# A change to a kernel

A Trainium2 kernel in Tile. Each change is traced through the code before it is run; then its result is given, and at the end why.

## The inputs

From the reference program:

~~~python
kernel_name = 'mk_conv_seq_d4_conv_nhwc256_5b2b37'
~~~

The reference program's inputs, by name, type and shape:

~~~text
x: float32 [4, 64, 256, 256]
L0_conv_z: float32 [1, 256, 33]
L0_conv_Xw1: float32 [33, 64]
L0_conv_Xb1: float32 [64]
L0_conv_Xw2: float32 [64, 64]
L0_conv_Xb2: float32 [64]
L0_conv_Xw3: float32 [64, 64]
L0_conv_Xb3: float32 [64]
L0_conv_Xwo: float32 [64, 64]
L0_conv_Xfreq: float32 [1, 64]
L0_conv_Yw1: float32 [33, 64]
L0_conv_Yb1: float32 [64]
L0_conv_Yw2: float32 [64, 64]
L0_conv_Yb2: float32 [64]
L0_conv_Yw3: float32 [64, 64]
L0_conv_Yb3: float32 [64]
L0_conv_Ywo: float32 [64, 64]
L0_conv_Yfreq: float32 [1, 64]
L0_conv_bias: float32 [64]
L1_conv_v: float32 [2, 1, 1, 256, 256]
L1_conv_conv_w: float32 [2, 64, 64]
L1_conv_tau: float32 [2, 1, 1, 256, 256]
L2_conv_z: float32 [1, 256, 33]
L2_conv_Xw1: float32 [33, 64]
L2_conv_Xb1: float32 [64]
L2_conv_Xw2: float32 [64, 64]
L2_conv_Xb2: float32 [64]
L2_conv_Xw3: float32 [64, 64]
L2_conv_Xb3: float32 [64]
L2_conv_Xwo: float32 [64, 64]
L2_conv_Xfreq: float32 [1, 64]
L2_conv_Yw1: float32 [33, 64]
L2_conv_Yb1: float32 [64]
L2_conv_Yw2: float32 [64, 64]
L2_conv_Yb2: float32 [64]
L2_conv_Yw3: float32 [64, 64]
L2_conv_Yb3: float32 [64]
L2_conv_Ywo: float32 [64, 64]
L2_conv_Yfreq: float32 [1, 64]
L2_conv_bias: float32 [64]
L3_conv_z: float32 [1, 256, 33]
L3_conv_Xw1: float32 [33, 64]
L3_conv_Xb1: float32 [64]
L3_conv_Xw2: float32 [64, 64]
L3_conv_Xb2: float32 [64]
L3_conv_Xw3: float32 [64, 64]
L3_conv_Xb3: float32 [64]
L3_conv_Xwo: float32 [64, 64]
L3_conv_Xfreq: float32 [1, 64]
L3_conv_Yw1: float32 [33, 64]
L3_conv_Yb1: float32 [64]
L3_conv_Yw2: float32 [64, 64]
L3_conv_Yb2: float32 [64]
L3_conv_Yw3: float32 [64, 64]
L3_conv_Yb3: float32 [64]
L3_conv_Ywo: float32 [64, 64]
L3_conv_Yfreq: float32 [1, 64]
L3_conv_bias: float32 [64]
~~~

## The kernel

This version passes the check below.

~~~python
import math
from contextlib import ExitStack
import numpy as np
import concourse.bass as bass
import concourse.tile as tile
from concourse import mybir
from concourse._compat import with_exitstack
F32 = mybir.dt.float32
AF = mybir.ActivationFunctionType
ALU = mybir.AluOpType
PSUM = bass.MemoryType.PSUM
DRAM = bass.MemoryType.DRAM
P = 128
B, C, N = 4, 64, 256
ROW = 64
BLOCKS = N // ROW
HALF = N // 2
EMB, ORDER = 33, 64
CONV = ("L0_conv_", "L2_conv_", "L3_conv_")
NL = len(CONV)
PERIOD = N + ROW
ITEMS = 3
SPAN = ITEMS * PERIOD
REPEATS = 12
SHARED = 16
COPIES = 2 * REPEATS * ITEMS
FIRST = 4
APART = 10
GROUPS = 2
NB = B // GROUPS
CI = 4 // NB
M = CI * NB
PAD = 128
ROUNDS = C // CI
HALVES = 2 * ROUNDS
STEPS = C
FULL = 2
A_PIECES = 2 * BLOCKS + 2
C_PIECES = 4 * BLOCKS + 2
AHEAD = 3
SHRINK = (1, 2, 3, 5, 6, 10, 11, 12, 14, 15)
SHRINK_FIRST = (8, 9, 10, 11, 12, 13, 14, 15, 16, 17)
W = 2 * N
PAIR = 2 * 2 * ROUNDS * NB * W + NB * W
IMAGES = (GROUPS, NB, ROUNDS, CI, BLOCKS, ROW, N)
TO_ROUNDS = (0, 2, 1, 5, 3, 4, 6)
INV_2PI = float(np.float32(1.0 / (2.0 * math.pi)))
ROUND = 12582912.0
C1 = 6.28125
C2 = float(np.float32(round((2.0 * math.pi - C1) * 2**21) / 2**21))
C3 = float(np.float32(2.0 * math.pi - C1 - C2))
PI = float(np.nextafter(np.float32(math.pi), np.float32(0.0)))
@with_exitstack
def conv_haar_kernel(
    ctx: ExitStack, tc: tile.TileContext, x, zT, w1, wbd, cols, wo, decay, wo_first, decay_first, bias, forward, inverse, pack, v, tau, per_level, v_rows, out
):
    nc = tc.nc
    ctx.enter_context(tc.manual_schedule())
    const = ctx.enter_context(tc.tile_pool(name="const", bufs=1))
    dram = ctx.enter_context(tc.tile_pool(name="dram", bufs=1, space=DRAM))
    def coefficients(name):
        return dram.tile([CI, STEPS // 2, PAIR], F32, tag=name, name=name)
    coef = [coefficients(f"coef{g}") for g in range(GROUPS)]
    mixed = [coefficients(f"mixed{g}") for g in range(GROUPS)]
    unshrunk = coefficients("unshrunk")
    thresholds = dram.tile([STEPS, 2, SHARED, 2 * W + PAD], F32, tag="thresholds", name="thresholds")
    filt = [dram.tile([ROUNDS, 2, REPEATS, ITEMS, PERIOD], F32, tag=f"filt{l}", name=f"filt{l}") for l in range(NL)]
    def pool(name, bufs, stack=ctx, **kw):
        return stack.enter_context(tc.tile_pool(name=name, bufs=bufs, reuse_waits="tile", **kw))
    ac = pool("ac", 2)
    acps = pool("acps", 4, space=PSUM)
    def big(tag, name, bufs):
        return ac.tile([P, 2 * M, N], F32, tag=tag, name=name, bufs=bufs)
    def blocks(images):
        return images.rearrange("p (i k) j -> p i k j", i=2)
    rings = [acps]
    asked = [0]
    def banks(name):
        ring = rings[asked[0] % len(rings)]
        asked[0] += 1
        return [ring.tile([P, 2, N], F32, tag="ps", name=f"{name}_{r}") for r in range(2)]
    def load_x(t):
        grp, r = divmod(t, ROUNDS)
        xs = big("in", f"x_{t}", 3)
        n = CI if grp == 0 else 2 * M
        for k in range(0, 2 * M, n):
            at = x[grp, r, :, k * N : (k + n) * N]
            nc.sync.dma_start(xs[:, k : k + n].rearrange("p n k -> p (n k)"), at)
        return xs
    def load_toeplitz(l, t):
        both = ac.tile([P, SPAN - ROW], F32, tag="toep", name=f"toep{l}_{t}", bufs=4)
        for r in range(2):
            for g in range(2):
                start = filt[l].offset + ((t % ROUNDS * 2 + r) * REPEATS + g) * SPAN - g * ROW // 2
                src = bass.AP(filt[l].tensor, start, [[SPAN - 4, 8], [SPAN - 1, 4], [1, SPAN - ROW]])
                at = r * ROW + g * ROW // 2
                nc.sync.dma_start(both[at : at + ROW // 2], src)
        return both
    early = ctx.enter_context(ExitStack())
    mp = early.enter_context(tc.tile_pool(name="mlp", bufs=1))
    mps = early.enter_context(tc.tile_pool(name="mlp_ps", bufs=2, space=PSUM))
    rings += [acps, pool("wide", 2, early, space=PSUM)]
    def constant(name, src, shape):
        t = mp.tile(shape, F32, tag=name, name=f"{name}_sb")
        nc.sync.dma_start(t, src)
        return t
    z_sb = constant("z", zT, [EMB, NL, N])
    w1_sb = constant("w1", w1, [EMB, NL, P])
    cols_sb = constant("cols", cols, [P, NL, 4])
    wbd_sb = [constant("wbd0", wbd[:, 0], [P, 2, P])]
    wo_first_sb = constant("wo_first", wo_first, [P, FIRST, COPIES])
    decay_first_sb = constant("decay_first", decay_first, [COPIES, FIRST, N])
    decay_sb = constant("decay", decay, [HALVES, ITEMS, N])
    wo_sb = constant("wo", wo, [P, NL, ITEMS, HALVES])
    def network(ls):
        n = len(ls)
        halves = 2 if ls == [0] else 1
        width = N // halves
        st = {}
        def part(name, c):
            return mp.tile([P, n, width], F32, tag=f"{name}{n}_{c}", name=f"{name}{ls[0]}_{c}", bufs=1)
        def columns(c):
            return slice(c * width, (c + 1) * width)
        def product(d, c):
            ps = st["ps", c] = mps.tile([P, n, width], F32, tag="ps", name=f"mlp_ps{ls[0]}{d}{c}")
            for e, l in enumerate(ls):
                if d == 0:
                    w, data = w1_sb[:, l, :], z_sb[:, l, columns(c)]
                else:
                    w, data = wbd_sb[l][:, d - 1, :], st["h"][:, e, columns(c)]
                nc.tensor.matmul(ps[:, e, :], w, data, start=True, stop=True)
        def shift(d, c):
            u, k, ps = part("u", c), part("k", c), st["ps", c]
            for e, l in enumerate(ls):
                nc.vector.tensor_scalar(
                    u[:, e, :], ps[:, e, :], cols_sb[:, l, d : d + 1], cols_sb[:, l, 3:4], ALU.add, ALU.mult
                )
            st["u", c], st["k", c] = u, k
        def reduce(step, c):
            u, k = st["u", c], st["k", c]
            if step == 0:
                nc.vector.tensor_scalar(k, u, INV_2PI, ROUND, ALU.mult, ALU.add)
            elif step == 1:
                nc.vector.tensor_scalar(k, k, ROUND, None, ALU.subtract)
            elif step < 5:
                nc.vector.scalar_tensor_tensor(u, k, -(C1, C2, C3)[step - 2], u, ALU.mult, ALU.add)
            else:
                nc.vector.tensor_scalar(u, u, PI, -PI, ALU.min, ALU.max)
        def sine(c):
            if c == 0:
                st["next"] = mp.tile([P, n, N], F32, tag=f"h{n}", name=f"h{ls[0]}", bufs=2)
            nc.scalar.activation(st["next"][:, :, columns(c)], st["u", c], AF.Sin)
            if c == halves - 1:
                st["h"] = st["next"]
        def repeated(r):
            ps = mps.tile([COPIES, N], F32, tag="ps", name=f"mlp_first{r}")
            nc.tensor.matmul(ps, wo_first_sb[:, r], st["h"][:, 0], start=True, stop=True)
            t = repeats[r]
            nc.vector.tensor_tensor(t[:, :N], ps, decay_first_sb[:, r], ALU.mult)
            nc.sync.dma_start(filt[0][r].rearrange("h c k e -> (h c k) e"), t)
        def last(e, k):
            l = ls[e]
            if k == 0:
                filters[l] = mp.tile([HALVES, ITEMS, PERIOD], F32, tag=f"padded{l}", name=f"padded{l}")
                nc.vector.memset(filters[l], 0.0)
            ps = st[l, k] = mps.tile([HALVES, N], F32, tag="ps", name=f"mlp_out{l}_{k}")
            nc.tensor.matmul(ps, wo_sb[:, l, k], st["h"][:, e, :], start=True, stop=True)
        def decayed(e, k):
            l = ls[e]
            nc.vector.tensor_tensor(filters[l][:, k, :N], st[l, k], decay_sb[:, k], ALU.mult)
        pieces = []
        for d in range(3):
            for c in range(halves):
                pieces += [lambda d=d, c=c: product(d, c), lambda d=d, c=c: shift(d, c)]
                pieces += [lambda k=k, c=c: reduce(k, c) for k in range(6)] + [lambda c=c: sine(c)]
        if ls == [0]:
            pieces += [lambda r=r: repeated(r) for r in range(2)]
            pieces += [lambda r=r: first_toep.append(load_toeplitz(0, r)) for r in range(2)]
            pieces += [lambda r=r: repeated(r) for r in range(2, FIRST)]
        ends = [(f, e, k) for e in range(n) for k in range(ITEMS) for f in (last, decayed)]
        return pieces + [lambda f=f, e=e, k=k: f(e, k) for f, e, k in ends]
    filters = {}
    first_toep = []
    repeats = [mp.tile([COPIES, PERIOD], F32, tag=f"first{r}", name=f"first{r}") for r in range(FIRST)]
    for t in repeats:
        nc.gpsimd.memset(t, 0.0)
    def spread(l, begin, end, parts):
        def put(copies):
            at = slice(2 * begin, 2 * end)
            src = filters[l][at].rearrange("p k e -> p (k e)").unsqueeze(1)
            to = filt[l].rearrange("t h c k e -> (t h) c (k e)")[at, copies]
            nc.sync.dma_start(to, src.to_broadcast([2 * (end - begin), copies.stop - copies.start, SPAN]))
        n = REPEATS // parts
        return [lambda c=c: put(slice(c * n, (c + 1) * n)) for c in range(parts)]
    first_x = [load_x(0)]
    forward_sb = const.tile([P, ROW], F32, tag="forward", name="forward_sb")
    nc.sync.dma_start(forward_sb, forward)
    inverse_sb = const.tile([P, ROW], F32, tag="inverse", name="inverse_sb")
    nc.sync.dma_start(inverse_sb, inverse)
    bias_sb = const.tile([P, NL * C], F32, tag="bias", name="bias_sb")
    nc.sync.dma_start(bias_sb, bias.partition_broadcast(P))
    for p in network([0]):
        p()
    def half(r):
        return slice(r * ROW, (r + 1) * ROW)
    def merged(one, other):
        both = [((k + 0.5) / len(of), p) for of in (one, other) for k, p in enumerate(of)]
        return [p for _, p in sorted(both, key=lambda x: x[0])]
    rest = []
    rest.append(lambda: wbd_sb.extend(constant(f"wbd{l}", wbd[:, l], [P, 2, P]) for l in (1, 2)))
    for p in network([1, 2]):
        rest += [lambda: None, p]
    for copy in spread(1, 0, ROUNDS, REPEATS // 2) + spread(2, 0, ROUNDS, REPEATS // 2):
        rest += [lambda: None] * (2 * APART - 4) + [copy]
    tau_sb = mp.tile([P, 2, W], F32, tag="tau", name="tau_sb")
    per_level_sb = mp.tile([P, N], F32, tag="per_level", name="per_level_sb")
    def load_thresholds():
        nc.sync.dma_start(per_level_sb, per_level.partition_broadcast(P))
        nc.sync.dma_start(tau_sb.rearrange("p i w -> p (i w)"), tau)
    def scale_thresholds():
        rows = tau_sb.rearrange("p i (h k) -> p (i h) k", k=N)
        nc.vector.tensor_tensor(rows, rows, per_level_sb.unsqueeze(1).to_broadcast([P, 4, N]), ALU.mult)
    def put_thresholds(copies):
        n = copies.stop - copies.start
        of = tau_sb.rearrange("p i w -> p (i w)").unsqueeze(1).to_broadcast([P, n, 2 * W])
        nc.sync.dma_start(thresholds.rearrange("s r c w -> (s r) c w")[:, copies, : 2 * W], of)
    puts = [lambda n=n: put_thresholds(slice(n, n + 1)) for n in range(SHARED)]
    rest = merged(rest, [lambda: None] * 2 + [load_thresholds, lambda: None, scale_thresholds] + puts)
    TILES = [(r, c) for r in range(2) for c in range(2)]
    def toeplitz(ps, data, t, j):
        for k in range(BLOCKS):
            for r, c in TILES:
                nc.tensor.matmul(
                    ps[r][half(c), j % 2, k * ROW :],
                    data[half(r), c, k, bass.ts(j, ROW)],
                    t(r, c)[:, : N - k * ROW],
                    start=k == 0,
                    stop=k == BLOCKS - 1,
                    tile_position=(r * ROW, c * ROW),
                )
    def haar(ps, pairs, matrix):
        for r, c in TILES:
            nc.tensor.matmul(
                ps[r][half(c)].rearrange("p h k -> p (h k)"),
                matrix[half(r)],
                pairs(r, c).rearrange("p h k -> p (h k)"),
                start=True,
                stop=True,
                tile_position=(r * ROW, c * ROW),
            )
    def filters_x(toep):
        return lambda r, c: toep[half(r), c * PERIOD : c * PERIOD + N]
    def filters_y(toep):
        return lambda r, c: toep[half(r), CI * PERIOD :]
    def forward_free(src, dst, name):
        cur, half = src, HALF
        whole = dst.rearrange("p n (k q) -> p n k q", k=BLOCKS)
        to = dst.rearrange("p n (k q) -> p (n k) q", k=BLOCKS)
        while half > 0:
            sums = nxt = None
            if half > 1:
                nxt = ac.tile([P, 2 * M, half], F32, tag=f"h{half}", name=f"{name}{half}", bufs=1)
                sums = nxt
            else:
                sums = whole[:, :, 0:1, 0]
            if half < BLOCKS:
                pair = cur.rearrange("p n (t q) -> p n t q", q=2)
                diffs = whole[:, :, half : 2 * half, 0]
            else:
                m = half // BLOCKS
                pair = cur.rearrange("p n (k t q) -> p (n k) t q", k=BLOCKS, q=2)
                diffs = to[:, :, m : 2 * m]
                sums = sums.rearrange("p n (k t) -> p (n k) t", k=BLOCKS)
            even, odd = pair[:, :, :, 0], pair[:, :, :, 1]
            nc.gpsimd.tensor_tensor(diffs, even, odd, ALU.subtract)
            yield
            nc.gpsimd.tensor_tensor(sums, even, odd, ALU.add)
            yield
            cur = nxt
            half //= 2
    def diffs(src, half):
        if half < BLOCKS:
            return src.rearrange("p n (k q) -> p n k q", k=BLOCKS)[:, :, half : 2 * half, 0]
        m = half // BLOCKS
        return src.rearrange("p n (k q) -> p (n k) q", k=BLOCKS)[:, :, m : 2 * m]
    def scales(src, power=1.0):
        half = 2
        while half < N:
            nc.scalar.mul(diffs(src, half), diffs(src, half), half**power)
            yield
            half *= 2
    def inverse_free(src, dst, name, engine, level):
        blocks = src.rearrange("p n (k q) -> p n k q", k=BLOCKS)
        cur, half = blocks[:, :, 0:1, 0], 1
        while half < N:
            o = dst
            if half < HALF:
                o = level(2 * half)
            d = diffs(src, half)
            if half < BLOCKS:
                s, pair = cur, o.rearrange("p n (t q) -> p n t q", q=2)
            else:
                s = cur.rearrange("p n (k t) -> p (n k) t", k=BLOCKS)
                pair = o.rearrange("p n (k t q) -> p (n k) t q", k=BLOCKS, q=2)
            for q, op in ((0, ALU.add), (1, ALU.subtract)):
                to = pair[:, :, :, q]
                if engine is nc.gpsimd:
                    engine.tensor_tensor(to, s, d, op)
                else:
                    engine.scalar_tensor_tensor(to, d, float(half * (1 - 2 * q)), s, ALU.mult, ALU.add)
                yield
            cur = o
            half *= 2
    waiting = []
    def later(op):
        waiting.append(op)
    def flush():
        ops = list(waiting)
        waiting.clear()
        for op in ops:
            op()
    def run(ops, count):
        for _ in range(count):
            next(ops, None)
    def all_rows(grp_tile, r, images, joined):
        parts = images.rearrange("(m q) (h n) k -> q m h (n k)", q=2, h=2)
        n = NB * W
        pairs = []
        for q in range(2):
            for h in (slice(0, 2),) if joined else (slice(0, 1), slice(1, 2)):
                at = grp_tile.offset + ((h.start * 2 + q) * ROUNDS + r) * n
                rows = [[PAIR, P // 2], [2 * ROUNDS * n, h.stop - h.start], [1, n]]
                pairs.append((bass.AP(grp_tile.tensor, at, rows), parts[q][:, h]))
        return pairs
    def phase_a():
        total = GROUPS * ROUNDS
        st = [dict() for _ in range(total)]
        def filters(t):
            if t < total:
                st[t]["toep"] = first_toep[t] if t < len(first_toep) else load_toeplitz(0, t)
        def load(t):
            if t < total:
                st[t]["x"] = first_x[t] if t < len(first_x) else load_x(t)
        def rows(t, j):
            s = st[t]
            if j == 0:
                s["y"] = big("t0", f"ay_{t}", 2)
            if j % 2 == 0:
                s["ps"] = banks(f"a1ps{j}_{t}")
            toeplitz(s["ps"], blocks(s["x"]), filters_x(s["toep"]), j)
            if j % 2:
                for r, ps in enumerate(s["ps"]):
                    y = blocks(s["y"])[:, r, j - 1 : j + 1]
                    later(lambda y=y, ps=ps: nc.scalar.copy(y, ps))
        def columns(t, j):
            s = st[t]
            if j == 0:
                s["x1"] = big("m0", f"x1_{t}", 2)
            if j % 2 == 0:
                s["ps2"] = banks(f"a2ps{j}_{t}")
            toeplitz(s["ps2"], blocks(s["y"]), filters_y(s["toep"]), j)
            if j % 2:
                for e, ps in enumerate(s["ps2"]):
                    later(lambda e=e, ps=ps: residual(t, e, j, ps))
            if j == BLOCKS - 1:
                s["fw"] = big("m1", f"fw_{t}", 2)
                s["ops"] = forward_free(s["x1"], s["fw"], f"f{t}_")
        def residual(t, e, j, ps):
            s = st[t]
            c = t % ROUNDS * CI + e
            to, old = (blocks(s[name])[:, e, j - 1 : j + 1] for name in ("x1", "x"))
            nc.vector.scalar_tensor_tensor(to, old, bias_sb[:, c : c + 1], ps, ALU.mult, ALU.add)
        def product(t, bp):
            s = st[t]
            if bp == 0:
                s["f"] = big("out", f"f_{t}", 2)
            two = banks(f"a3ps{bp}_{t}")
            fw = blocks(s["fw"])
            haar(two, lambda r, c: fw[half(r), c, 2 * bp : 2 * bp + 2], forward_sb)
            for b, ps in enumerate(two):
                f = s["f"][:, 4 * bp + 2 * b : 4 * bp + 2 * b + 2]
                copy = nc.scalar.copy if bp else nc.vector.tensor_copy
                later(lambda f=f, ps=ps, copy=copy: copy(f, ps))
        def store(t):
            for to, f in all_rows(coef[t // ROUNDS], t % ROUNDS, st[t]["f"], t >= ROUNDS):
                nc.sync.dma_start(to, f)
            st[t].clear()
        middle = BLOCKS + 2
        def piece(t, j):
            flush()
            if t == 0 and j == 0:
                filters(0)
                filters(1)
                load(0)
                load(1)
            if j == 1 and t < 2:
                copies[t]()
            if j == 2:
                filters(t + 2)
            if j < middle and 1 < t:
                run(st[t - 2]["ops"], 3 if j < BLOCKS else 2)
            if j < BLOCKS:
                if t < total:
                    rows(t, j)
            elif j < middle:
                if 2 < t:
                    product(t - 3, j - BLOCKS)
            elif 0 < t <= total:
                columns(t - 1, j - middle)
            if j == middle + 1 and t > 2:
                store(t - 3)
            if j == A_PIECES - 1:
                load(t + 2)
        copies = spread(0, FIRST, ROUNDS, 2)
        pieces = [lambda t=t, j=j: piece(t, j) for t in range(total) for j in range(A_PIECES)]
        last = [lambda: [piece(total, j) for j in range(BLOCKS + 1)]]
        last += [lambda j=j: piece(total, j) for j in range(BLOCKS + 1, A_PIECES)]
        last += [lambda bp=bp: (flush(), product(total - 2, bp)) for bp in range(2)]
        t = total - 1
        end = [lambda: (flush(), run(st[t]["ops"], 16), store(t - 1))]
        end += [lambda bp=bp: (flush(), product(t, bp)) for bp in range(2)]
        end.append(lambda: (flush(), store(t)))
        return pieces, last, end
    def phase_b(grp):
        units = 2 * STEPS
        mixers = []
        def raw(u):
            return grp == GROUPS - 1 and u % 2 == 1 and FULL <= u // 2 < STEPS
        st = [dict() for _ in range(STEPS)]
        un = [dict() for _ in range(units)]
        pieces = []
        def step_of(ap, s, images):
            n = NB * W
            at = ap.offset + s // 2 * PAIR + s % 2 * P // CI * n
            rows = bass.AP(ap.tensor, at, [[n, P // CI], [STEPS // 2 * PAIR, CI], [1, n]])
            return rows, images.rearrange("p b w -> p (b w)")
        def load_f(s):
            if s >= STEPS:
                return
            d = st[s]
            d["f"] = bp.tile([P, NB, W], F32, tag="ft", name=f"ft_{grp}_{s}", bufs=4)
            rows, f = step_of(coef[grp], s, d["f"])
            nc.sync.dma_start(f, rows)
        def load_v(s):
            if s >= STEPS:
                return
            d = st[s]
            d["v"], d["tau"] = [], []
            def fetch(first, count, tag):
                t = bp.tile([P, 2, count, W], F32, tag=tag, name=f"{tag}_{grp}_{first}_{s}", bufs=3)
                at = slice(first * W, (first + count) * W)
                nc.sync.dma_start(t[:, 0].rearrange("p i w -> p (i w)"), v[s, :, at])
                of = thresholds[s].rearrange("r c w -> (r c) w")[:, at].unsqueeze(1).to_broadcast([2 * SHARED, C // SHARED, count * W])
                nc.sync.dma_start(t[:, 1].rearrange("p i w -> p (i w)"), of)
                d["v"] += [t[:, 0, i] for i in range(count)]
                d["tau"] += [t[:, 1, i] for i in range(count)]
            fetch(0, 2 if grp < GROUPS - 1 else 1, "v")
            if grp == GROUPS - 1 and not raw(2 * s + 1):
                fetch(1, 1, "raw")
        def four(name, at, b, tag, bufs):
            tiles = [st[s][name] for s in range(2)]
            tiles.append(bp.tile([P, NB, W], F32, tag=tag, name=f"spare_{name}_{grp}_{b}", bufs=bufs))
            return [t[at, b, bass.ts(h, N)] for t in tiles for h in range(2)]
        def join(image):
            a, b, c, d, t, u = four("f", half(image), image, "m", 3)
            op = nc.vector.tensor_tensor
            op(t, a, b, ALU.add)
            op(b, a, b, ALU.subtract)
            op(u, c, d, ALU.add)
            op(d, c, d, ALU.subtract)
            nc.vector.tensor_scalar(c, b, math.sqrt(2.0), None, ALU.mult)
            nc.vector.tensor_scalar(d, d, math.sqrt(2.0), None, ALU.mult)
            op(a, t, u, ALU.add)
            op(b, t, u, ALU.subtract)
        def part():
            a, b, c, d, t, u = four("g", half(0), slice(0, NB), "x", 2)
            op = nc.vector.tensor_tensor
            yield op(t, a, b, ALU.add)
            yield op(b, a, b, ALU.subtract)
            yield nc.vector.tensor_scalar(u, c, math.sqrt(2.0), None, ALU.mult)
            yield op(a, t, u, ALU.add)
            yield nc.vector.tensor_scalar(d, d, math.sqrt(2.0), None, ALU.mult)
            yield op(c, b, d, ALU.add)
            yield op(d, b, d, ALU.subtract)
            yield op(b, t, u, ALU.subtract)
        parted = part()
        def mix(u):
            s, i = divmod(u, 2)
            un[u]["f4"] = bps.tile([P, NB, W], F32, tag="f4", name=f"f4_{grp}_{u}", bufs=1)
            for b in range(NB):
                for r in range(2):
                    q = r ^ b
                    nc.tensor.matmul(
                        un[u]["f4"][half(q), b, :],
                        mixers[0][half(r), bass.ts(i, C)],
                        st[s]["f"][half(r), b],
                        start=True,
                        stop=True,
                        tile_position=(r * ROW, q * ROW),
                    )
        def both(u, name):
            return st[u // 2][name][u % 2].unsqueeze(1).to_broadcast([P, NB, W])
        def multiply(u):
            if raw(u):
                t = st[u // 2]["raw"] = bp.tile([P, NB, W], F32, tag="raw", name=f"raw_{grp}_{u}", bufs=3)
                nc.vector.tensor_copy(t, un[u]["f4"])
                return
            un[u]["x"] = bp.tile([P, NB, W], F32, tag="x", name=f"x_{grp}_{u}", bufs=2)
            nc.vector.tensor_tensor(un[u]["x"], un[u]["f4"], both(u, "v"), ALU.mult)
        def sign(u):
            if raw(u):
                return
            un[u]["m"] = bp.tile([P, NB, W], F32, tag="m", name=f"m_{grp}_{u}", bufs=3)
            nc.scalar.activation(un[u]["m"], un[u]["x"], AF.Sign)
        def magnitude(u):
            if raw(u):
                return
            if grp == GROUPS - 1:
                un[u]["a"] = un[u]["x"]
            else:
                un[u]["a"] = bps.tile([P, NB, W], F32, tag="a", name=f"a_{grp}_{u}", bufs=1)
            nc.scalar.activation(un[u]["a"], un[u]["x"], AF.Abs)
        def less(u):
            if raw(u):
                return
            nc.vector.tensor_tensor(un[u]["a"], un[u]["a"], both(u, "tau"), ALU.subtract)
        def threshold(u):
            if raw(u):
                return
            nc.vector.scalar_tensor_tensor(un[u]["m"], un[u]["a"], 0.0, un[u]["m"], ALU.max, ALU.mult)
        def exchange(s):
            st[s]["other"] = bp.tile([P, W], F32, tag="other", name=f"other_{grp}_{s}", bufs=2)
            for q in range(2):
                nc.scalar.copy(st[s]["other"][half(q)], st[s]["f"][half(1 - q), 1])
        def add(u):
            s, i = divmod(u, 2)
            if raw(u):
                un[u].clear()
                return
            m = un[u]["m"]
            if i:
                nc.gpsimd.tensor_tensor(st[s]["g"], st[s]["g"], m, ALU.add)
            else:
                g = st[s]["g"] = bp.tile([P, NB, W], F32, tag="gt", name=f"gt_{grp}_{s}", bufs=3)
                nc.gpsimd.tensor_tensor(g[:, 0], m[:, 0], st[s]["f"][:, 0], ALU.add)
                nc.gpsimd.tensor_tensor(g[:, 1], m[:, 1], st[s]["other"], ALU.add)
            un[u].clear()
        def store(s):
            to, g = step_of(mixed[grp], s, st[s]["g"])
            nc.sync.dma_start(to, g)
            st[s].clear()
        def store_raw(s):
            if s < FULL:
                t = st[s]["raw"] = bp.tile([P, NB, W], F32, tag="raw", name=f"none_{grp}_{s}", bufs=3)
                nc.gpsimd.memset(t, 0.0)
            to, g = step_of(unshrunk, s, st[s]["raw"])
            nc.sync.dma_start(to, g)
        def piece(u, j):
            s, i = divmod(u, 2)
            if j == 0:
                if u < units:
                    multiply(u)
                if 0 < u <= units and grp == GROUPS - 1:
                    less(u - 1)
                if 1 < u <= units + 1:
                    add(u - 2)
                if i == 0 and s > 3 and not raw(2 * s - 3):
                    store(s - 2)
                if i and raw(2 * s - 1):
                    store(s - 1)
            elif j == 1:
                if 0 < u <= units and grp < GROUPS - 1:
                    less(u - 1)
                if u + 1 < units and grp < GROUPS - 1:
                    mix(u + 1)
                if u < units:
                    sign(u)
                if i and s < STEPS and grp == GROUPS - 1:
                    store_raw(s)
                if 0 < u <= units:
                    threshold(u - 1)
                if i == 0 and s > 0:
                    load_v(s + 2)
                    if grp < GROUPS - 1:
                        load_f(s + 3)
            else:
                if u + 1 < units and grp == GROUPS - 1:
                    mix(u + 1)
                if i and s > 0 and grp == GROUPS - 1:
                    load_f(s + 3)
                if u < units:
                    magnitude(u)
                if i == 0 and s < STEPS:
                    exchange(s)
            at = 3 * (u - 6) + j - 2
            if 0 <= at < 4:
                run(parted, 2)
            if at == 3:
                store(0)
                store(1)
        def start():
            mixers.append(bp.tile([P, P], F32, tag="mix", name=f"mix_{grp}", bufs=1))
            nc.sync.dma_start(mixers[0], pack)
            for s in range(4):
                load_f(s)
            for s in range(3):
                load_v(s)
        pieces += [start] + [lambda: None] * 10 + [lambda: [join(b) for b in range(NB)], lambda: mix(0)]
        for u in range(units + 2):
            for j in range(3):
                pieces.append(lambda u=u, j=j: piece(u, j))
        pieces.append(lambda: piece(units + 2, 0))
        return pieces
    def phase_c():
        total = GROUPS * ROUNDS
        alone = total - ROUNDS
        stores = []
        st = [dict() for _ in range(total)]
        def load(t, k=slice(0, 4)):
            if t >= total:
                return
            if t < 2:
                g = bp.tile([P, 2, 2, W], F32, tag="v", name=f"g_{t}", bufs=3)
                st[t]["g"] = g.rearrange("p i k w -> p (i k w)").rearrange("p (n k) -> p n k", k=N)
            elif k.start == 0:
                st[t]["g"] = big("in", f"g_{t}", 3)
                st[t]["scales"] = scales(st[t]["g"])
            for rows, g in all_rows(mixed[t // ROUNDS], t % ROUNDS, st[t]["g"], False)[k]:
                nc.sync.dma_start(g, rows)
        def load_raw(t):
            if alone <= t < total:
                r = st[t]["raw"] = late["sb"].tile([P, 2 * M, N], F32, tag="raw", name=f"raw_{t}", bufs=2)
                for rows, to in all_rows(unshrunk, t % ROUNDS, r, False):
                    nc.sync.dma_start(to, rows)
        def load_rows():
            late["rows"] = late["sb"].tile([P, 2, 2, W], F32, tag="rows", name="rows")
            for r in range(2):
                nc.sync.dma_start(late["rows"][half(r)].rearrange("p k s w -> p (k s w)"), v_rows)
        def scale_rows():
            for k in range(2):
                for op in scales(late["rows"][:, k].rearrange("p s (h k) -> p (s h) k", h=2), (1.0, 0.5)[k]):
                    pass
        def shrink(t, k, order):
            if not alone <= t < total:
                return
            s = st[t]
            def split(name, h):
                return s[name].rearrange("p (s b h) k -> p s b (h k)", s=2, b=NB)[:, h]
            def rows(k, h):
                return late["rows"][:, k, h].unsqueeze(1).to_broadcast([P, NB, W])
            h, op = divmod(order.index(k), 5) if k in order else (0, -1)
            if op == 0:
                if h == 0:
                    s["shrunk"] = late["sb"].tile([P, 2 * M, N], F32, tag="shrunk", name=f"shrunk_{t}", bufs=2)
                s["x"] = late["ps"].tile([P, NB, W], F32, tag="x", name=f"x_{t}_{h}")
                nc.vector.tensor_tensor(s["x"], split("raw", h), rows(0, h), ALU.mult)
            elif op == 1:
                nc.scalar.activation(split("shrunk", h), s["x"], AF.Sign)
            elif op == 2:
                nc.scalar.activation(s["x"], s["x"], AF.Abs)
            elif op == 3:
                nc.vector.tensor_tensor(s["x"], s["x"], rows(1, h), ALU.subtract)
            elif op == 4:
                to = split("shrunk", h)
                nc.vector.scalar_tensor_tensor(to, s["x"], 0.0, to, ALU.max, ALU.mult)
        def scaled(t, count):
            if count and 1 < t < total:
                run(st[t]["scales"], count)
        def filters(t, l):
            if t < total:
                st[t]["toep", l] = load_toeplitz(l, t)
        def levels(t):
            if t >= 2:
                return lambda n: ac.tile([P, 2 * M, n], F32, tag=f"h{n}", name=f"i{t}_{n}", bufs=1)
            images = dict(n=2 * M)
            most, rest = (bp.tile([P, NB, W], F32, tag=tag, name=f"i{t}_{tag}", bufs=n) for tag, n in (("m", 3), ("x", 2)))
            most, rest = (k.rearrange("p b w -> p (b w)") for k in (most, rest))
            cut = lambda k, at, n: k[:, at : at + 2 * M * n].rearrange("p (n k) -> p n k", **images)
            return lambda n: cut(most, 0, n) if n == HALF else cut(rest, 2 * M * (n - 2), n)
        def sums(t):
            if t < total:
                s = st[t]
                if t >= alone:
                    for h in range(2):
                        to, of = (s[k].rearrange("p (s n) k -> p s (n k)", s=2)[:, h] for k in ("g", "shrunk"))
                        nc.gpsimd.tensor_tensor(to, to, of, ALU.add)
                s["ci"] = big("t1", f"ci_{t}", 2)
                s["ops"] = inverse_free(s["g"], s["ci"], f"i{t}_", nc.vector if t < 2 else nc.gpsimd, levels(t))
        def step(t, count):
            if t < total:
                run(st[t]["ops"], count)
        def product(t, h):
            if t >= total:
                return
            s = st[t]
            if h == 0:
                s["y"] = big("m1", f"z_{t}", 2)
            two = banks(f"c0ps{h}_{t}")
            ci = s["ci"].rearrange("p (s b h) k -> p s b h k", s=2, b=2)
            haar(two, lambda r, c: ci[half(r), h, c], inverse_sb)
            for e, ps in enumerate(two):
                z = blocks(s["y"])[:, e, 2 * h : 2 * h + 2]
                copy = nc.vector.tensor_copy if e and t >= alone else nc.scalar.copy
                later(lambda z=z, ps=ps, copy=copy: copy(z, ps))
        def rows(t, l, j):
            s = st[t]
            if j == 0:
                s["half", l] = big("t0", f"ch{l}_{t}", 2)
            if j % 2 == 0:
                s["ps", l] = banks(f"c{l}r{j}_{t}")
            toeplitz(s["ps", l], blocks(s["y"]), filters_x(s["toep", l]), j)
            if j % 2:
                for r, ps in enumerate(s["ps", l]):
                    y = blocks(s["half", l])[:, r, j - 1 : j + 1]
                    later(lambda y=y, ps=ps: nc.scalar.copy(y, ps))
        def columns(t, l, j):
            s = st[t]
            if j == 0:
                s["new"] = big("out", f"o_{t}", 2) if l == 2 else big("m0", f"cy_{t}", 2)
            if j % 2 == 0:
                s["ps", l] = banks(f"c{l}c{j}_{t}")
            toeplitz(s["ps", l], blocks(s["half", l]), filters_y(s["toep", l]), j)
            if j % 2:
                new, old = blocks(s["new"]), blocks(s["y"])
                for e, ps in enumerate(s["ps", l]):
                    later(lambda e=e, ps=ps: residual(t, l, e, j, new, old, ps))
            if j == BLOCKS - 1:
                s["y"] = s["new"]
        def residual(t, l, e, j, new, old, ps):
            at = l * C + t % ROUNDS * CI + e
            to, of = new[:, e, j - 1 : j + 1], old[:, e, j - 1 : j + 1]
            nc.vector.scalar_tensor_tensor(to, of, bias_sb[:, at : at + 1], ps, ALU.mult, ALU.add)
            if l == 2 and t == total - 1:
                nc.sync.dma_start(blocks(out[t // ROUNDS, t % ROUNDS])[:, e, j - 1 : j + 1], to)
        def store(t):
            if t < total - 1:
                n = 2 * CI if t < alone else CI
                for k in range(0, 2 * M, n):
                    stores.append(lambda k=k, y=st[t]["y"]: nc.sync.dma_start(out[t // ROUNDS, t % ROUNDS][:, k : k + n], y[:, k : k + n]))
            st[t].clear()
            for put in stores[: len(stores) if t >= alone else 1]:
                put()
            del stores[: len(stores) if t >= alone else 1]
        R1, C2, R2, C1 = 0, BLOCKS + 1, 2 * BLOCKS + 1, 3 * BLOCKS + 2
        def piece(t, j):
            flush()
            if j == 0:
                sums(t + 2)
            if t >= alone - AHEAD:
                if j == 1:
                    load(t + 3)
            elif t == 0:
                pass
            elif j in (1, 3, 5, 7):
                load(t + 3, slice(j // 2, j // 2 + 1))
            if stores and j == C2 + BLOCKS + 3:
                stores.pop(0)()
            if j == 2:
                filters(t + 1, 1)
            if j == C2 + BLOCKS + 1 and t > 1:
                store(t - 2)
            if j == R2 + BLOCKS:
                filters(t, 2)
            first = t == alone - AHEAD
            if t >= alone - AHEAD:
                if j == 0 and first:
                    load_rows()
                if j == 3 and first:
                    load_raw(alone)
                if j == 7 and first:
                    scale_rows()
                if j == (2 * BLOCKS + 1 if first else BLOCKS + 1):
                    load_raw(t + AHEAD + 1)
                shrink(t + AHEAD, j, SHRINK_FIRST if first else SHRINK)
            if R1 <= j < R1 + BLOCKS:
                if t < total:
                    rows(t, 1, j - R1)
            elif C2 <= j < C2 + BLOCKS:
                if 1 < t:
                    columns(t - 2, 2, j - C2)
            elif R2 <= j < R2 + BLOCKS:
                if 0 < t <= total:
                    rows(t - 1, 2, j - R2)
            elif j >= C1:
                if t < total:
                    columns(t, 1, j - C1)
            else:
                product(t + 1, int(j > BLOCKS))
            if t == 0:
                scaled(3, 2 * (2 * BLOCKS <= j < C1))
                scaled(2, int(j > 0))
            else:
                scaled(t + 3, {11: 3, 12: 2, 15: 1, 16: 1}.get(j, 0))
            if j > 0:
                step(t + 2, 1)
        def start():
            load(0)
            load(1)
            filters(0, 1)
            sums(0)
            sums(1)
        before = [start] + [lambda t=t: step(t, 1) for t in range(2) for _ in range(16)]
        before += [lambda t=t: load(t) for t in (2, 3)]
        haar_first = [lambda h=h: (flush(), product(0, h)) for h in range(2)]
        pieces = [lambda t=t, j=j: piece(t, j) for t in range(total + 2) for j in range(C_PIECES)]
        pieces.append(lambda: (flush(), store(total - 1)))
        return before, haar_first, pieces
    def beside(main, side, lead, tail, weights=(1,)):
        weights = [weights[k % len(weights)] for k in range(len(main))]
        all_of = sum(weights[lead : len(main) - tail])
        done = 0
        for k, p in enumerate(main):
            p()
            want = len(side) * sum(weights[lead : k + 1]) // max(1, all_of)
            for q in side[done:want]:
                q()
            done = max(done, want)
    late = {}
    (a, a_last, a_end), (c_before, c_first, c) = phase_a(), phase_c()
    cut_a, cut_c = (ROUNDS + 2) * A_PIECES + BLOCKS + 4, (ROUNDS - AHEAD) * C_PIECES
    beside(a[:cut_a], rest, 2, 3 * A_PIECES)
    early.close()
    rings[:] = [acps]
    during = ctx.enter_context(ExitStack())
    bp = pool("b", 2, during)
    bps = pool("bps", 2, during, space=PSUM)
    beside(a[cut_a : -2 * A_PIECES], phase_b(0), 2, 0)
    a = a[-2 * A_PIECES :]
    c_start, c_sums, c_loads = c_before[0], c_before[1:-2], c_before[-2:]
    half_way = len(c_sums) // 2
    beside([c_start] + a[:A_PIECES], [], 0, 0)
    beside([c_loads[0]] + a[A_PIECES:], c_sums[:half_way], 1, 0)
    mid = 3 * BLOCKS + 2
    beside(a_last[:1] + c_loads[1:] + a_last[1:] + c_first + a_end[:1], c_sums[half_way:], 2, 3)
    during.close()
    bp = pool("b2", 2, during)
    rings[:] = [acps, acps, pool("wide2", 2, space=PSUM)]
    bps = pool("bps2", 2, during, space=PSUM)
    main = c[:BLOCKS] + c[mid:C_PIECES] + a_end[1:] + c[BLOCKS:mid] + c[C_PIECES:cut_c]
    beside(main, phase_b(1), len(a_end) - 1 + 2 * BLOCKS, 0)
    during.close()
    late["sb"] = pool("late", 1)
    late["ps"] = pool("late_ps", 1, space=PSUM)
    beside(c[cut_c:], [], 0, 0)
def _haar(n):
    m = np.eye(n)
    length = n
    while length > 1:
        e, o = m[:length:2].copy(), m[1:length:2].copy()
        m[: length // 2] = (e + o) * math.sqrt(0.5)
        m[length // 2 : length] = (e - o) * math.sqrt(0.5)
        length //= 2
    return m
def _order():
    at = np.zeros((BLOCKS, ROW), np.int64)
    for k in range(BLOCKS):
        at[k, 0] = k
        for q in range(1, ROW):
            m = 1 << (q.bit_length() - 1)
            at[k, q] = (BLOCKS - 1 + k) * m + q
    return at.reshape(-1)
def _decay():
    t = np.linspace(0.0, 1.0, N, dtype=np.float32)[None, :]
    deltas = np.linspace(math.log(0.01) / 1.5, math.log(0.01) / 0.3, C, dtype=np.float32)[:, None]
    d = np.exp(-t * np.abs(deltas)).astype(np.float32)
    return np.concatenate([d, d / np.float32(2 * N)], axis=0)
def _blocks(a, b):
    m = np.zeros((2 * ORDER, 2 * ORDER), np.float32)
    m[:ORDER, :ORDER] = a
    m[ORDER:, ORDER:] = b
    return m
def kernel(**inputs):
    import concourse.bacc as bacc
    from concourse.bass_utils import run_bass_kernel_spmd
    a = {k: np.asarray(v) for k, v in inputs.items()}
    f = np.ascontiguousarray
    order = _order()
    full = _haar(N)
    w = np.abs(full).max(axis=1)
    def padded(rows):
        return f(np.concatenate([rows, np.zeros((*rows.shape[:-1], PAD), np.float32)], axis=-1))
    def ordered(name):
        return a[f"L1_conv_{name}"].reshape(2, N, N)[:, order][:, :, order]
    def by_block(name):
        return ordered(name)[1].reshape(BLOCKS, ROW, N).transpose(1, 0, 2).reshape(ROW, BLOCKS * N)
    def by_row(name):
        m = ordered(name)
        m = m.reshape(2, 2, 2, ROW // 2, 2, N).transpose(3, 1, 4, 0, 2, 5)
        return m.reshape(STEPS, 2, 2, W)
    signs = np.sign(full)[order][:ROW, :ROW]
    signs[0] = 1.0
    scaled = signs * w[order][:ROW, None] / math.sqrt(N)
    signs = signs * w[order][:ROW, None] / math.sqrt(N)
    pack = a["L1_conv_conv_w"].transpose(2, 0, 1).reshape(C, P)
    filters = [[[r * CI, r * CI + 1, C + r * CI + h] for h in range(2)] for r in range(ROUNDS)]
    filters = np.array(filters).reshape(HALVES, ITEMS)
    first = np.repeat(filters.reshape(ROUNDS, 2, 1, ITEMS)[:FIRST], REPEATS, axis=2).reshape(FIRST, COPIES)
    wo = [_blocks(a[p + "Xwo"], a[p + "Ywo"]) for p in CONV]
    arrays = {
        "x": padded(a["x"].reshape(IMAGES).transpose(TO_ROUNDS).reshape(GROUPS, ROUNDS, P, 2 * M * N)),
        "zT": f(np.stack([a[p + "z"].reshape(N, EMB).T for p in CONV], axis=1)),
        "w1": f(np.stack([np.concatenate([a[p + "Xw1"], a[p + "Yw1"]], axis=1) for p in CONV], axis=1)),
        "wbd": f(
            np.stack(
                [np.stack([_blocks(a[p + "X" + w], a[p + "Y" + w]) for w in ("w2", "w3")], axis=1) for p in CONV],
                axis=1,
            )
        ),
        "cols": f(
            np.stack(
                [
                    np.stack(
                        [np.concatenate([a[p + s + n].reshape(-1) for s in "XY"]) for n in ("b1", "b2", "b3", "freq")],
                        axis=1,
                    )
                    for p in CONV
                ],
                axis=1,
            )
        ),
        "wo": f(np.stack([w[:, filters.T] for w in wo], axis=1)),
        "decay": f(_decay()[filters]),
        "wo_first": f(np.stack([wo[0][:, c] for c in first], axis=1)),
        "decay_first": f(np.stack([_decay()[c] for c in first], axis=1)),
        "bias": f(np.concatenate([a[p + "bias"] for p in CONV])),
        "forward": f(np.concatenate([signs.T, signs.T[:, np.arange(ROW) ^ 1]]).astype(np.float32)),
        "inverse": f(np.concatenate([scaled] * 2).astype(np.float32)),
        "pack": f(np.concatenate([pack, pack])),
        "v": padded(np.repeat(by_row("v")[:, :, None], C, axis=2).reshape(STEPS, P, 2 * W)),
        "tau": f(by_row("tau").reshape(P, 2 * W)),
        "per_level": f((1.0 / (w[order] * math.sqrt(N))).astype(np.float32)),
        "v_rows": f(np.stack([by_block("v"), by_block("tau")], axis=1)),
    }
    nc = bacc.Bacc("TRN2", target_bir_lowering=False, num_devices=1)
    args = [
        nc.dram_tensor(f"in_{n}", m.shape, mybir.dt.from_np(m.dtype), kind="ExternalInput").ap()
        for n, m in arrays.items()
    ]
    args.append(nc.dram_tensor("out", (GROUPS, ROUNDS, P, CI * BLOCKS, N), F32, kind="ExternalOutput").ap())
    with tile.TileContext(nc) as tc:
        conv_haar_kernel(tc, *args)
    r = run_bass_kernel_spmd(nc, [{f"in_{n}": m for n, m in arrays.items()}], core_ids=[0])
    out = np.asarray(r.results[0]["out"]).reshape([IMAGES[k] for k in TO_ROUNDS])
    return f(out.transpose(np.argsort(TO_ROUNDS)).reshape(B, C, N, N))
~~~

## The check

Each version is built for the chip and then run in the instruction-level simulator with its race detector on. The run must end, and the outputs must be finite and agree with the reference within bounds. A version can fail by a data race, a semaphore race, a deadlock, NaN or inf, wrong values, a read of memory that it has not written, or a refusal by the build. The simulator fills memory that was never written with NaN and refuses most reads of bytes that still belong to an earlier tile. Tile gives a tile its slot at its first write; tiles of one tag take their slots in the order in which the code first writes them, while other ready work may be reordered; a deadlock over slots is found when the kernel is built.

## Change 1, to the kernel above

~~~diff
--- before.py
+++ after.py
@@ -39,6 +39,7 @@
 C_PIECES = 4 * BLOCKS + 2
 AHEAD = 3
 SHRINK = (1, 2, 3, 5, 6, 10, 11, 12, 14, 15)
+FILLERS = ((10, 4), (8, 26))
 SHRINK_FIRST = (8, 9, 10, 11, 12, 13, 14, 15, 16, 17)
 W = 2 * N
 PAIR = 2 * 2 * ROUNDS * NB * W + NB * W
@@ -484,10 +485,24 @@
             yield op(d, b, d, ALU.subtract)
             yield op(b, t, u, ALU.subtract)
         parted = part()
+        def idle(ps, count):
+            for _ in range(count):
+                for r in range(2):
+                    for q in range(2):
+                        nc.tensor.matmul(
+                            ps[half(q), :P],
+                            mixers[0][half(r), :C],
+                            mixers[0][half(r)],
+                            start=True,
+                            stop=True,
+                            tile_position=(r * ROW, q * ROW),
+                        )
         def mix(u):
             s, i = divmod(u, 2)
             un[u]["f4"] = bps.tile([P, NB, W], F32, tag="f4", name=f"f4_{grp}_{u}", bufs=1)
             for b in range(NB):
+                if u == 0:
+                    idle(un[u]["f4"][:, b], FILLERS[grp][b])
                 for r in range(2):
                     q = r ^ b
                     nc.tensor.matmul(
~~~

### Trace

**Step 1. The diff, hunk by hunk.**
- Hunk 1 adds the constant `FILLERS = ((10, 4), (8, 26))`, indexed `[grp][b]`.
- Hunk 2, first part, adds `idle(ps, count)`: `count` rounds of four matmuls over `r`, `q` in 0..1. Each writes `ps[half(q), :P]` in PSUM, reads `mixers[0]` (SBUF, tag `mix`) as both operands, has `start=True, stop=True` and `tile_position=(r * ROW, q * ROW)`.
- Hunk 2, second part, calls `idle(un[u]["f4"][:, b], FILLERS[grp][b])` in `mix` at `u == 0`, before the real matmuls of each `b`. The tile is tag `f4`, pool `bps`, `bufs=1`, shape `[128, 2, 512]` fp32. No semaphore, pool or tag is added.

**Step 2. Indices and names.** `grp` is 0 or 1 and `b` runs over `NB = 4 // 2 = 2`, so every lookup is in range: counts 10 and 4 for group 0, 8 and 26 for group 1. `half` inside `idle` resolves to the kernel-level function `half(r)`, because `phase_b` assigns no local of that name. `mix(0)` is called once per group, by `lambda: mix(0)`; `piece` only calls `mix(u + 1)`.

**Step 3. Are the operands legal?** `mixers[0]` is `[P, P]` fp32.
- Stationary `mixers[0][half(r), :C]` is `[64, 64]`: K = 64, M = 64.
- Moving `mixers[0][half(r)]` is `[64, 128]`: K = 64, N = 128.
- Output `ps[half(q), :P]` is `[64, 128]` fp32, 512 bytes per partition, inside one bank.

Both inputs start at partition `64r`, the row position; the output starts at partition `64q`, the column position. TensorE reads SBUF and writes PSUM. Shapes and positions are consistent with each other.

**Step 4. Who writes `mixers[0]` before the first read?** `start()` runs `nc.sync.dma_start(mixers[0], pack)`, and `pack` is `np.concatenate([pack, pack])`, `[128, 128]`, so all bytes are written. `start` stands twelve pieces ahead of `mix(0)`, and Tile makes the first filler wait for that DMA as a read after a write. The products are finite weights times finite weights. No unwritten read and no NaN arises here.

**Step 5. Space and slots.** `W = 512`, so `f4` is 2 × 512 × 4 = 4096 bytes per partition: `b = 0` is one whole 2 KiB bank, `b = 1` the next. No tile is added. The first write of `f4_{grp}_0` is now a filler, at the same point in program order as the old first write, so the slot order of tag `f4` is unchanged and no new slot cycle forms.

**Step 6. Do the filler values reach the result?** For `b = 0` the real matmuls have `q = r ^ 0`: (r 0, q 0) writes partitions 0–63 and (r 1, q 1) writes partitions 64–127, all 512 columns, with `start=True`. For `b = 1`: (r 0, q 1) and (r 1, q 0), again both halves in full. Each overwrites the filler columns 0–127 and clears the written-bits of only its own two quadrants. Provided the writes land in issue order, `multiply(0)` reads the same values as before.

**Step 7. Which row tile writes which bank and quadrants?** One round of `idle` for bank `b`, in issue order:

| # | r | q | tile | partitions | columns |
|---|---|---|---|---|---|
| 1 | 0 | 0 | (0, 0) | 0–63 | 0–127 |
| 2 | 0 | 1 | (0, 64) | 64–127 | 0–127 |
| 3 | 1 | 0 | (64, 0) | 0–63 | 0–127 |
| 4 | 1 | 1 | (64, 64) | 64–127 | 0–127 |

The output does not depend on `r`. Matmuls 1 and 3 come from different row tiles and write the same bank, the same quadrants and the same bytes, with only matmul 2 between them. The same holds for 2 and 4. The second round repeats it: its matmul 1 (row tile 0) follows matmul 3 (row tile 64) of the round before onto partitions 0–63. The last round, round 10 for group 0 and `b = 0`, ends with matmul 4, and the first real matmul, tile (0, 0), then writes partitions 0–63 two instructions after tile (64, 0) wrote them.

**Step 8. Does anything keep two row tiles apart in that bank?** All these instructions are on TensorE. The Trainium skill, "TensorE: Matmul & The Clock Gate", states that matmuls start and end in program order, but also that matmuls on different row groups run at the same time, their starts about 4 ns apart. Program order therefore fixes which ends last, and does not stop matmuls 1 and 3 from writing together: four 64×64 tiles fill the array without conflict, and each streams 128 columns, far longer than the start offset.

The Trainium skill, "PSUM — Partial Sum Buffer", states that different column tiles may use one bank at once on disjoint partitions, that different row tiles may not, and that software must synchronise them. It records two TensorE writes from different row tiles into one bank and quadrant raising the collision error at 4 or more fp32 columns per matmul. These have 128.

Tile gives two TensorE instructions on one bank queue order only, with no semaphore. `idle` adds no wait, drain or dependency, and no instruction of another engine touches `f4` between the fillers. The pair (1, 3) is an unsynchronised write-write conflict on one bank and quadrant.

**Step 9. Is this pattern new?** `toeplitz` and `haar` write `ps[r][half(c)]`: `banks()` returns two tiles of `[128, 2, 256]` fp32, 2 KiB each, so each row tile has a bank of its own. The original `mix` does put both row tiles into one bank `b`, but `q = r ^ b` keeps them on disjoint quadrants, and the two writers of a given partition half go to different banks. Across units, (bank, half) pairs always keep the same row tile, and the read in `multiply` lies between successive uses of the slot. The fillers are the first place where one bank and quadrant receives both row tiles back to back.

**Step 10. Neighbours and waits.** The 14 × 4 = 56 fillers of group 0 and 34 × 4 = 136 of group 1 sit between the convolution matmuls of phases A and C, which write `acps` and `wide2` tiles in other banks. They wait only for the `pack` DMA and the `f4` slot, both issued earlier, so no circular wait appears. The real matmuls still wait for `join`. No semaphore is written by hand.

**Step 11. Weighing.** Shapes, space, initialisation and slot order all close, and final values would be right if writes were strictly serial. The fault left is the row-tile conflict of steps 7 and 8, present on every schedule because nothing but queue order stands between the instructions. It is first met at `mix(0)` of group 0, `b = 0`, first round, when tile (64, 0) writes partitions 0–63 of the bank that tile (0, 0) is writing. The builder might refuse it beforehand, or the detector might accept queue order; the printed lines decide neither. The expected result is a PSUM bank conflict reported as a data race.

Verdict before the run: it fails with a data race (chance of passing: 17 in 100).

### Result

The version failed with a data race.

~~~text
PsumBankConflict: PSUM bank conflict (core 0): PE WRITE(f4_0_0_7402) and the earlier PE WRITE(f4_0_0_7402) both use PSUM bank 4, partitions 0-31, and nothing orders them: the earlier instruction is PE instruction #4818 and engine PE is only synchronized with PE instructions through #4769. PSUM collision: two Tensor Engine matmuls from different row tiles (stationary operands at SBUF partitions 0 and 64, tiling mode 64x64) write the same PSUM bank quadrant (partitions 0-63 and 0-63) without ordering. The PE array runs different row tiles of one tiling mode concurrently; on trn2 this is NRT error 1004 (PSUM_COLLISION) at 4 or more fp32 columns per matmul and silently wrong sums at 1-2 columns.
Prior Instruction I-7403 :  PE Matmult wait:S[DMAHW2_49]>=928 out=[dt.float32@f4_0_0_7402_set:[[1024, 64], [1, 128]]] in=[dt.float32@mix_0_7214_set:[[128, 64], [1, 128]], dt.float32@mix_0_7214_set:[[128, 64], [1, 64]]] start_tensor_calc=True stop_tensor_calc=True tile_size=(64, 64) tile_position=(0, 0) 
Current Instruction I-7405 :  PE Matmult out=[dt.float32@f4_0_0_7402_set:[[1024, 64], [1, 128]]] in=[dt.float32@mix_0_7214_set+8192:[[128, 64], [1, 128]], dt.float32@mix_0_7214_set+8192:[[128, 64], [1, 64]]] start_tensor_calc=True stop_tensor_calc=True tile_size=(64, 64) tile_position=(64, 0) 
~~~

## Trying a fix

Steps 7 and 8 found it: `f4_0_0_7402` is the tile of `mix(0)`, I-7403 is filler 1 at tile (0, 0) and I-7405 filler 3 at (64, 0), both on partitions 0-63 of bank 4. The repair must give each row tile its own quadrants; `r ^ b`, as in `mix`, does so.

~~~diff
--- before.py
+++ after.py
@@ -486,8 +486,8 @@
             yield op(b, t, u, ALU.subtract)
         parted = part()
-        def idle(ps, count):
+        def idle(ps, b, count):
             for _ in range(count):
                 for r in range(2):
-                    for q in range(2):
+                    for q in (r ^ b, r ^ b):
                         nc.tensor.matmul(
                             ps[half(q), :P],
@@ -503,5 +503,5 @@
             for b in range(NB):
                 if u == 0:
-                    idle(un[u]["f4"][:, b], FILLERS[grp][b])
+                    idle(un[u]["f4"][:, b], b, FILLERS[grp][b])
                 for r in range(2):
                     q = r ^ b
~~~

In bank `b`, row tile `r` now writes only half `r ^ b`, in the fillers and in the real matmuls alike, so no quadrant sees both row tiles. Each round keeps four matmuls: 56 in group 0 and 136 in group 1. Repeated writes come from one tile, in queue order, and are overwritten. No space is added. The remaining risk is group 1, which the failed run did not reach, where fillers touch a reused slot before `join` is awaited. Chance of passing: 91 in 100.

The patched version passed the check.

The run confirms the cause and shows nothing wrong in group 1; it was not run on a chip. The patch cures the fault and keeps all 56 and 136 fillers. It gives up the spread over four array tiles: in each bank a round now uses two tiles, each twice. "The repair must give each row tile its own quadrants" is too strong: a bank for each row tile, as in `toeplitz`, also separates them.

## Why change 1 failed

The Trainium skill, "PSUM — Partial Sum Buffer", gives the rule: TensorE writes from different row tiles to one bank and quadrant at the same time collide, so a chip would be harmed too (not run). Before the change, `q = r ^ b` left each partition half of a bank to one row tile. Row tiles still share a bank on disjoint quadrants; that page's vendor quotation bars a whole bank, its measurement one quadrant, so the pass leaves the chip open.

The trace in hindsight. The verdict before the run was right. Steps 7 and 8 decided it, and step 11 named the place, group 0, first round. The result settles both doubts of step 11: the build did not refuse the kernel, and the detector does not accept queue order across row tiles of one tiling mode that write one bank and quadrant. The passing patched version keeps the operands, the slot and the fillers' place before the real matmuls, so it bears out steps 3 to 5 for these, and step 10 on the absence of a circular wait. It also agrees with step 6: in it the real matmuls overwrite the filler columns and the outputs are right. Step 6's values were not run with the fillers as first written. Step 10's "They wait only for the `pack` DMA and the `f4` slot" leaves out the queue: the fillers of `b = 1` also stand in the queue behind the real matmuls of `b = 0`, one of which waits for `join`.

To carry over. When a change adds matmuls with `tile_position`, filler ones included, list for each PSUM bank and quadrant the row positions that write it. Two row tiles on one bank and quadrant with only queue order between them can collide, even if the values are overwritten later.
